# A change to a kernel

A Trainium2 kernel in raw Bass. Each change is traced through the code before it is run; then its result is given, and at the end why.

## The inputs

From the reference program:

~~~python
kernel_name = 'mk_adaln_d1_jaxref_r8_50730a'
_drawn_inputs = setup_inputs
def setup_inputs(seed: int=0):
    np.random.seed(seed)
    _w = jnp.asarray
    def _L0_attn_setup():
        import jax, jax.numpy as jnp
        import numpy as np
        from jax import lax
        BLOCK_LEN = 128
        NEG_INF = -1000000000.0
        key = jax.random.key(seed)
        ks = jax.random.split(key, 8)
        N, L, Dm = (2, 1024, 512)
        W, H, dh = (128, 16, 64)
        s = lambda fan: 1.0 / np.sqrt(fan)
        return {'inputs': jax.random.normal(ks[0], (N, L, Dm), jnp.float32), 'conv_w': jax.random.normal(ks[1], (3, Dm, 3 * W), jnp.float32) * s(3 * Dm), 'conv_b': jnp.zeros((3 * W,), jnp.float32), 'wq': jax.random.normal(ks[2], (W, H, dh), jnp.float32) * s(W), 'bq': jnp.zeros((H, dh), jnp.float32), 'wk': jax.random.normal(ks[3], (W, H, dh), jnp.float32) * s(W), 'bk': jnp.zeros((H, dh), jnp.float32), 'wv': jax.random.normal(ks[4], (W, H, dh), jnp.float32) * s(W), 'bv': jnp.zeros((H, dh), jnp.float32), 'wo': jax.random.normal(ks[5], (H, dh, W), jnp.float32) * s(H * dh), 'bo': jnp.zeros((W,), jnp.float32), 'proj_w': jax.random.normal(ks[6], (W, Dm), jnp.float32) * s(W), 'proj_b': jnp.zeros((Dm,), jnp.float32)}
    _L0_attn_in = _L0_attn_setup()
    def _L0_ffn_setup():
        import jax, jax.numpy as jnp
        import numpy as np
        GROUP = 128
        key = jax.random.key(seed)
        k1, k2, k3 = jax.random.split(key, 3)
        B, S, IN, OUT = (4, 256, 512, 512)
        x = jax.random.normal(k1, (B, S, IN), dtype=jnp.float16)
        weight = jax.random.normal(k2, (OUT, IN), dtype=jnp.float16) * jnp.float16(0.02)
        scales = jax.random.uniform(k3, (OUT, IN // GROUP), dtype=jnp.float16, minval=0.5, maxval=1.5)
        return {'x': x, 'weight': weight, 'scales': scales}
    _L0_ffn_in = _L0_ffn_setup()
    _L0_c = _w((lambda *s: np.random.randn(*s).astype(np.float32) * 0.05)(2, 512))
    _L0_wmod = _w((lambda *s: np.random.randn(*s).astype(np.float32) * 0.05)(512, 6 * 512) * 512 ** (-0.5))
    _d = {'L0_attn_inputs': _L0_attn_in['inputs'], 'L0_attn_conv_w': _L0_attn_in['conv_w'], 'L0_attn_conv_b': _L0_attn_in['conv_b'], 'L0_attn_wq': _L0_attn_in['wq'], 'L0_attn_bq': _L0_attn_in['bq'], 'L0_attn_wk': _L0_attn_in['wk'], 'L0_attn_bk': _L0_attn_in['bk'], 'L0_attn_wv': _L0_attn_in['wv'], 'L0_attn_bv': _L0_attn_in['bv'], 'L0_attn_wo': _L0_attn_in['wo'], 'L0_attn_bo': _L0_attn_in['bo'], 'L0_attn_proj_w': _L0_attn_in['proj_w'], 'L0_attn_proj_b': _L0_attn_in['proj_b'], 'L0_ffn_weight': _L0_ffn_in['weight'], 'L0_ffn_scales': _L0_ffn_in['scales'], 'L0_c': _L0_c, 'L0_wmod': _L0_wmod}
    _x0 = _d['L0_attn_inputs']
    _d['L0_attn_inputs'] = jax.random.normal(jax.random.fold_in(jax.random.key(seed), 1), (2, 1024, 512), dtype=_x0.dtype)
    del _x0
    return _d
def setup_inputs(seed=0):
    import zlib
    import numpy as np
    out = dict(_drawn_inputs(seed))
    spreads = {'L0_attn_conv_b': (0.0, 0.3),
     'L0_attn_bq': (0.0, 0.8),
     'L0_attn_bk': (0.0, 0.8),
     'L0_attn_bv': (0.0, 0.327),
     'L0_attn_bo': (0.0, 0.329),
     'L0_attn_proj_b': (0.0, 0.314)}
    factors = {}
    for name, (base, spread) in spreads.items():
        noise = np.random.default_rng([zlib.crc32(name.encode()), seed]).standard_normal(out[name].shape)
        drawn = base * np.exp(spread * noise) if base else spread * noise
        out[name] = jnp.asarray(drawn.astype(out[name].dtype))
    for name, factor in factors.items():
        out[name] = (out[name] * factor).astype(out[name].dtype)
    return out
~~~

## The kernel

This version passes the check below. Parts that the changes do not touch are left out, as marked.

~~~python
from contextlib import ExitStack
import concourse.bass as bass
from concourse import mybir
F32 = mybir.dt.float32
F32R = mybir.dt.float32r
F16 = mybir.dt.float16
BF16 = mybir.dt.bfloat16
ALU = mybir.AluOpType
ACT = mybir.ActivationFunctionType
AX_X = mybir.AxisListType.X
P = 128
EPS = 1e-5
NEG_INF = -1.0e9
GATE_FLOOR = 0.25
def adaln_block(nc, x, conv_w, conv_b, wq, bq, wk, bk, wv, bv, wo, bo, proj_w, proj_b,
                ffn_w, ffn_s, c, wmod, out):
    NB, L, D = x.shape
# ... lines 18 to 20 left out
    DT = D // P
    GT = 512
    BLK = GT // P
    T = NB * L
    G = T // GT
# ... lines 26 to 28 left out
    UNITS = 2 * BLK
# ... lines 30 to 39 left out
    with ExitStack() as ctx:
        def sb(name, shape, dt=F32):
            return ctx.enter_context(nc.sbuf_tensor(name, shape, dt))
        def sem(name):
            return ctx.enter_context(nc.semaphore(name))
# ... lines 45 to 61 left out
        at = 0
# ... lines 63 to 79 left out
        mod_stage = [work[:, i * DT * D:(i + 1) * DT * D].rearrange("p (k n) -> p k n", k=DT) for i in range(2)]
        at = 2 * DT * D
        cw_raw = work[:, at:at + TAPS * DT * W3].rearrange("p (t k w) -> p t k w", t=TAPS, k=DT); at += TAPS * DT * W3
        wqkv_raw = work[:, at:at + 3 * HE].rearrange("p (m n) -> p m n", m=3); at += 3 * HE
        wo_raw = work[:, at:at + JT * W].rearrange("p (j w) -> p j w", j=JT); at += JT * W
        pw_raw = work[:, at:at + D]; at += D
        pb_rows = work[:, at:at + D]; at += D
        c_m3 = work[:, at:at + 2 * GH].rearrange("p (s i) -> p s i", s=2); at += 2 * GH
        assert at <= work.shape[1]
        at = 0
        qh = work[:, at:at + JT * GT].rearrange("p (j t) -> p j t", j=JT); at += JT * GT
        kh = work[:, at:at + JT * GT].rearrange("p (j t) -> p j t", j=JT); at += JT * GT
        vh = work[:, at:at + 2 * HE].rearrange("p (s n) -> p s n", s=2); at += 2 * HE
        prob = work[:, at:at + 2 * HU * P].rearrange("p (s h k) -> p s h k", s=2, h=HU); at += 2 * HU * P
        probT = work[:, at:at + 2 * HU * P].rearrange("p (s h k) -> p s h k", s=2, h=HU); at += 2 * HU * P
        assert at <= work.shape[1]
        cT = sb("cT", [P, 3 * T])
        xin = sb("xin", [P, BLK, D])
        xr = sb("xr", [P, BLK, D])
        w16 = xr[:, 2:4, :].bitcast(F16)
        spare = sb("spare", [P, 2, GT + 2])
        pw_tmp = xin[:, 0:NB, :]
        y16 = sb("y16", [P, 2, D], F16)
        gb_rows = sb("gb_rows", [P, NB * D])
        shift_rows = sb("shift_rows", [P, NB * D])
        pbga_rows = sb("pbga_rows", [P, NB * D])
        cx = [xr[:, 0:2, :].rearrange("p a n -> p (a n)"), shift_rows[:, :]]
# ... lines 107 to 120 left out
        by = sb("by", [P, 1])
# ... lines 122 to 130 left out
        halo_x = sb("halo_x", [2 * NB, D])
# ... lines 132 to 143 left out
        rows_in, halo_in, x_in, c_in = sem("rows_in"), sem("halo_in"), sem("x_in"), sem("c_in")
        cw_in = [sem(f"cw_in{d}") for d in range(DT)]
        mod_in = [sem("mod_in0"), sem("mod_in1")]
        wqkv_in, wo_in, pw_in, ffn_in, xr_in, out_sent = (sem("wqkv_in"), sem("wo_in"), sem("pw_in"), sem("ffn_in"),
                                                          sem("xr_in"), sem("out_sent"))
        ident_done, const_done, mask_done = sem("ident_done"), sem("const_done"), sem("mask_done")
        ccols_ready, ccols_done, cols_ready, cols_done, silu_exp, silu_step = (sem("ccols_ready"), sem("ccols_done"), sem("cols_ready"),
                                                                              sem("cols_done"), sem("silu_exp"), sem("silu_step"))
        mod_ready, modrow_done, modcol_ready, mod_done, gate_step = (sem("mod_ready"), sem("modrow_done"), sem("modcol_ready"),
                                                                     sem("mod_done"), sem("gate_step"))
        cusum_done, cuhi_done, culo_done = sem("cusum_done"), sem("cuhi_done"), sem("culo_done")
        whi_done, wlo_done = sem("whi_done"), sem("wlo_done")
        halo_step, halo_rstd, halo_ready = sem("halo_step"), sem("halo_rstd"), sem("halo_ready")
        ga_ready, ga_done, gb_ready, gb_done = sem("ga_ready"), sem("ga_done"), sem("gb_ready"), sem("gb_done")
        pwhi_done, pwlo_done = sem("pwhi_done"), sem("pwlo_done")
        w16_done, wt_ready, wt_done = sem("w16_done"), sem("wt_ready"), sem("wt_done")
        sel_done, sbhi_done, sblo_done, shiftrow_ready, shiftrow_done = (sem("sel_done"), sem("sbhi_done"), sem("sblo_done"),
                                                                         sem("shiftrow_ready"), sem("shiftrow_done"))
        shift_ready, shift_done, by_ready, by_done = sem("shift_ready"), sem("shift_done"), sem("by_ready"), sem("by_done")
        st1, ag1, var1, rstd1, xn_done = sem("st1"), sem("ag1"), sem("var1"), sem("rstd1"), sem("xn_done")
        cur1_done, t1_ready, h_done, halo_put = sem("cur1_done"), sem("t1_ready"), sem("h_done"), sem("halo_put")
        cx_done, cx_hid, cx_lod, c_m3_done, c_half = (sem("cx_done"), sem("cx_hid"), sem("cx_lod"), sem("c_m3_done"),
                                                        sem("c_half"))
        conv_tile, conv_ready, c_done = sem("conv_tile"), sem("conv_ready"), sem("c_done")
        cs_hid, cs_lod = sem("cs_hid"), sem("cs_lod")
        qk_ready, qk_act, qk_dve = sem("qk_ready"), sem("qk_act"), sem("qk_dve")
        v_ready, v_act = sem("v_ready"), sem("v_act")
        s_ready, max_done, exp_done, inv_done, norm_done = (sem("s_ready"), sem("max_done"), sem("exp_done"),
# ... lines 172 to 178 stand in the diff
        f_ready, y16_done, gy_done, out_ready = sem("f_ready"), sem("y16_done"), sem("gy_done"), sem("out_ready")
        Y16_FREE, OUT_FREE, C_FREE = BLK, 2, 3
        def f32(ap):
# ... lines 182 to 185 left out
        def s_bank(u, half):
            return bank[(2 * u + half) % 4]
# ... lines 188 to 193 left out
        def released(g, use):
            if use < 0:
                g, use = g - 1, use + USES
            if use < 2 * JT:
                return (qk_dve, qk_count(QK_DVE, g, use)) if use in QK_DVE else (qk_act, qk_count(QK_ACT, g, use))
# ... lines 199 to 210 stand in the diff
        def turn_bank(g, kind, n):
            turns, at = find_turn(g, kind, n)
            return bank[turns[at][2]]
        def turn_free(g, kind, n):
            turns, at = find_turn(g, kind, n)
            before = [t for t in turns[:at] if t[2] == turns[at][2]]
            if not before:
                before, g = [t for t in TURNS if t[2] == turns[at][2]], g - 1
            kind, n, _ = before[-1]
            if kind == "ffn":
                return y16_done, Y16_FREE + BLK * g + n + 1
            if kind == "probs":
                return pt_done, 2 * UNITS * (g + 1)
            done, of_group, each = {"out": (o_lod, UNITS, 1), "wo": (y_lod, 2, 1), "proj": (x1_done, BLK, 1),
                                    "norm": (h2_lod, 2 * DT, 2), "score": (exp_done, 2 * UNITS, 1)}[kind]
            return done, of_group * g + each * (n + 1)
        @block.sync
        def _(sp):
            sp.dma_start(c_rows[:, :], c.rearrange("b (k p) -> (b k) p", p=P)).then_inc(c_in, 16)
            for r in range(2):
                sp.dma_start(halo_x[NB * r:NB * (r + 1), :], x[:, GT - r, :]).then_inc(halo_in, 16)
            sp.dma_start(mod_stage[0], mod_rows[SCALE1]).then_inc(mod_in[0], 16)
            sp.dma_start(xin[:, :, :], x_rows[0]).then_inc(x_in, 16)
            sp.dma_start(mod_stage[1], mod_rows[SHIFT]).then_inc(mod_in[1], 16)
            for d in range(DT):
                sp.dma_start(cw_raw[:, :, d, :], conv_rows[:, :, d, :]).then_inc(cw_in[d], 16)
                if d == 0:
                    sp.dma_start(rows[R_CB:R_BQ, :], conv_b.rearrange("(m p) -> m p", p=P)).then_inc(rows_in, 16)
                    for at, bias in ((R_BQ, bq), (R_BK, bk), (R_BV, bv)):
                        sp.dma_start(rows[at:at + JT, :], bias.rearrange("h e -> (h e)").rearrange("(j p) -> j p", p=P)).then_inc(rows_in, 16)
                    sp.dma_start(rows[R_BO:NR, :], bo.rearrange("(a p) -> a p", a=1)).then_inc(rows_in, 16)
            for n, part in enumerate((GATE1, SHIFT2)):
                sp.wait_ge(mod_ready, n + 1)
                sp.dma_start(mod_stage[n], mod_rows[part]).then_inc(mod_in[n], 16)
            with sp.Fori(0, G - 1) as i:
                sp.wait_ge(t1_ready, i * DT + DT)
                sp.dma_start(xin[:, :, :], x_rows[i + 1]).then_inc(x_in, 16)
            for n, part in enumerate((SCALE2, GATE2)):
                sp.wait_ge(mod_ready, n + 3)
                sp.dma_start(mod_stage[n], mod_rows[part]).then_inc(mod_in[n], 16)
            sp.wait_ge(wt_ready, DT)
# ... lines 252 to 258 stand in the diff
                sp.wait_ge(out_sent, i * (16 * BLK) + 16 * BLK)
                sp.dma_start(xr[:, :, :], x_rows[i + 1]).then_inc(xr_in, 16)
            store(G - 1)
            sp.wait_ge(out_sent, 16 * BLK * G)
        @block.gpsimd
        def _(pool):
            nc.gpsimd.memset(ident[:, :], 0.0).then_inc(ident_done, 1)
            pool.wait_ge(ident_done, 1)
            nc.gpsimd.affine_select(out=ident[:, :], in_=ident[:, :], compare_op=ALU.not_equal, fill=1.0, base=0,
# ... lines 268 to 271 left out
            nc.gpsimd.memset(credit[:, 0:1], 0.0).then_inc(out_ready, OUT_FREE)
# ... lines 273 to 281 left out
            def edges(g, d):
                n = DT * g + d
                if not isinstance(g, int) or n >= 2:
                    pool.wait_ge(cx_done, 3 * n - 3)
                nc.gpsimd.tensor_copy(spare[:, d % 2, 0:GT + 2:GT + 1], halo[:, d, bass.ds(2 * g, 2)]).then_inc(halo_put, 1)
# ... lines 287 to 302 left out
            nc.gpsimd.affine_select(out=mask[:, :, :], in_=mask[:, :, :], compare_op=ALU.is_ge, fill=NEG_INF, base=0,
# ... lines 304 to 322 left out
            def normalise(g, u):
                for half in range(2):
                    n = 2 * UNITS * g + 2 * u + half + 1
                    pool.wait_ge(inv_done, n)
                    p = prob[:, u % 2, half * HB:(half + 1) * HB, :]
                    r = row_inv[:, u % 2, half * HB:(half + 1) * HB].unsqueeze(2).to_broadcast((P, HB, P))
                    nc.gpsimd.tensor_tensor(p, p, r, ALU.mult).then_inc(norm_done, 1)
            def residual_bias(g, b):
                pool.wait_ge(ga_done, NB)
                pool.wait_ge(xr_in, 16 * g + 16)
                nc.gpsimd.tensor_tensor(xr[:, b, :], xr[:, b, :], pbga_rows[:, bass.ds(g // GPB * D, D)],
                                        ALU.add).then_inc(xrb_done, 1)
            def final_add(g, b):
                pool.wait_ge(gy_done, BLK * g + b + 1)
                nc.gpsimd.tensor_tensor(xr[:, b, :], spare[:, b % 2, 0:D], xr[:, b, :], ALU.add).then_inc(out_ready, 1)
# ... lines 338 to 348 left out
            with pool.Fori(0, G - 1) as i:
                units(i)
                final_add(i, 0)
                final_add(i, 1)
                rsqrt(var2, rstd2, 2 * i + 2, 2, BLK)
                normalise(i + 1, 0)
                final_add(i, 2)
# ... lines 356 to 363 stand in the diff
            nc.scalar.copy(credit[:, 2:3], neg_half[:, 0:1]).then_inc(c_done, C_FREE)
            act.wait_ge(ccols_done, 1)
            nc.scalar.activation(silu[:, 0, :], c_cols[:, :], ACT.Exp, scale=-1.0).then_inc(silu_exp, 1)
# ... lines 367 to 382 left out
            def activations(g, d):
# ... lines 384 to 386 left out
                if not isinstance(g, int) or n >= 2:
                    act.wait_ge(cx_done, 3 * n - 3)
                act.wait_ge(t1_ready, n + 1)
                nc.scalar.activation(spare[:, d % 2, 1:GT + 1], bank[6 + d % 2][:, :], ACT.Identity,
                                     bias=cur1[:, 0, d, :], scale=cur1[:, 1, d, :]).then_inc(h_done, 1)
            def inputs_high(g, d):
# ... lines 393 to 395 left out
                elif not isinstance(g, int) and d == 0:
                    act.wait_ge(conv_tile, (DT - 1) * g)
                elif not isinstance(g, int):
# ... lines 399 to 419 left out
            for m, w in enumerate((wq, wk, wv)):
# ... lines 421 to 423 left out
            act.dma_start(pb_rows, proj_b.rearrange("(a d) -> a d", a=1).to_broadcast((P, D))).then_inc(pw_in, 16)
# ... lines 425 to 450 left out
            def split(g, m):
                if isinstance(g, int):
                    act.wait_ge(c_done, C_FREE + 3 * G)
                if not isinstance(g, int):
# ... lines 455 to 470 left out
            def exponentials(g, u):
                for half in range(2):
# ... lines 473 to 479 stand in the diff
                        ins = nc.scalar.activation(prob[:, u % 2, k, :], s[:, h, :], ACT.Exp,
                                                   bias=neg_max[:, u % 2, k:k + 1], accum_out=row_sum[:, u % 2, k:k + 1])
                    ins.then_inc(exp_done, 1)
            def o_high(g, u):
                act.wait_ge(o_ready, UNITS * g + u + 1)
                if u == 4:
                    act.wait_ge(wo_ready, 2 * g + 1)
                nc.scalar.copy(oT_hi[:, HB * (u % 2):HB * (u % 2 + 1), (u // 2 % 2) * P:(u // 2 % 2 + 1) * P],
                               heads_of(turn_bank(g, "out", u))).then_inc(o_hid, 1)
            def y_high(g, k):
                act.wait_ge(wo_ready, 2 * g + k + 1)
                act.wait_ge(by_done, 1)
                nc.scalar.activation(yT_hi[:, 2 * P * k:2 * P * (k + 1)], turn_bank(g, "wo", k)[:, 0:2 * P], ACT.Identity,
                                     bias=by[:, 0:1]).then_inc(y_hid, 1)
            def h2_high(g, n):
                act.wait_ge(cur2_done, g + 1)
                act.wait_ge(t2_ready, 4 * g + n + 1)
                for e in range(2):
                    d = 2 * (n % 2) + e
                    nc.scalar.activation(h2_hi[:, d, n // 2 * 2 * P:(n // 2 + 1) * 2 * P],
                                         turn_bank(g, "norm", n)[:, e * 2 * P:(e + 1) * 2 * P], ACT.Copy,
                                         scale=cur2[:, 0, d, :]).then_inc(h2_hid, 1)
            def units(g, ahead=None):
# ... lines 503 to 512 stand in the diff
                def fill(*tiles):
                    for t in tiles:
                        qk_out(ahead, t)
                split(ahead, 2)
                fill(0, 1)
# ... lines 518 to 528 stand in the diff
                split(0, m)
            for t in QK_ACT:
                qk_out(0, t)
                if t in (8, 11):
                    for d in ((0, 1), (2, 3))[t == 11]:
                        act.wait_ge(wt_ready, d + 1)
                        nc.scalar.copy(wT[:, d, :], bank[6 + d % 2][:, :].bitcast(F16)[:, 0:D]).then_inc(wt_done, 1)
            act.wait_ge(shiftrow_ready, 1)
            nc.scalar.copy(shift_row[:, :], bank[5][0:2 * NB, :]).then_inc(shiftrow_done, 1)
            for b in range(NB):
                act.wait_ge(shift_ready, b + 1)
                nc.scalar.copy(shift_rows[:, b * D:(b + 1) * D], bank[6 + b][:, :]).then_inc(shift_done, 1)
# ... lines 541 to 544 left out
            for b in range(NB):
                act.wait_ge(ga_done, NB + b + 1)
                nc.scalar.copy(pw_hi[:, b * D:(b + 1) * D], pw_tmp[:, b, :]).then_inc(pwhi_done, 1)
# ... lines 548 to 557 left out
            act.wait_ge(pt_ready, 2 * UNITS * G)
            act.wait_ge(o_ready, UNITS * G - 2)
            nc.scalar.copy(probT[:, (UNITS - 1) % 2, HB:HU, :], heads_of(bank[5])).then_inc(pt_done, 1)
            for u in range(5, UNITS):
                o_high(G - 1, u)
# ... lines 563 to 568 left out
        def _(dve):
# ... lines 570 to 573 left out
            nc.vector.tensor_scalar(silu[:, 1, :], silu[:, 0, :], 1.0, None, ALU.add).then_inc(silu_step, 1)
# ... lines 575 to 580 left out
            def norm_variance(g, st, ag, var, first=0, last=BLK):
# ... lines 582 to 586 left out
                nc.vector.tensor_scalar(vare[:, first:last], mv[:, first:last, 1], EPS, None, ALU.add).then_inc(var, 1)
# ... lines 588 to 603 left out
            nc.vector.tensor_scalar(halo_st[:, 8:9], halo_st[:, 7:8], EPS, None, ALU.add).then_inc(halo_step, 1)
# ... lines 605 to 608 left out
            def mod_part(n, part):
                dve.wait_ge(modcol_ready, n + 1)
                src = bank[6 + n % 2][:, 0:DT * NB].rearrange("p (k b) -> p k b", b=NB)
                if part in (SCALE1, SCALE2):
                    nc.vector.tensor_scalar(modT[:, part], src, 1.0, None, ALU.add).then_inc(mod_done, 1)
                elif part in (SHIFT, SHIFT2):
                    nc.vector.tensor_copy(modT[:, part], src).then_inc(mod_done, 1)
                else:
# ... lines 617 to 620 left out
                    nc.vector.tensor_scalar(gate_tmp[:, 1], gate_tmp[:, 1], -1.0, None, ALU.add).then_inc(gate_step, 1)
# ... lines 622 to 624 left out
            def weight_sums(d):
# ... lines 626 to 629 left out
                nc.vector.tensor_tensor(cu_sum[:, 0, :], cw_raw[:, 0, d, :], cw_raw[:, 2, d, :], ALU.add).then_inc(cusum_done, 1)
                dve.wait_ge(cusum_done, 3 * d + 1)
                nc.vector.tensor_tensor(cu_sum[:, 1, :], cu_sum[:, 0, :], cw_raw[:, 1, d, :], ALU.subtract).then_inc(cusum_done, 1)
                nc.vector.tensor_tensor(cu_sum[:, 0, :], cu_sum[:, 0, :], cw_raw[:, 1, d, :], ALU.add).then_inc(cusum_done, 1)
# ... lines 634 to 648 left out
            for k, (part, op, dst, a) in enumerate(((SCALE1, ALU.mult, halo_m[:, :, :, :], src),
                                                    (SHIFT, ALU.add, inner, halo_m[:, :, :, :]))):
# ... lines 651 to 653 left out
            def inputs(g, d):
# ... lines 655 to 657 left out
                if not isinstance(g, int) or n >= 2:
                    dve.wait_ge(cx_lod, n - 1)
                h, c4 = spare[:, d % 2, :], cx[d % 2]
                nc.vector.tensor_tensor(c4[:, 0:GT].rearrange("p (s i) -> p i s", s=2), h[:, 0:GT].rearrange("p (i s) -> p i s", s=2),
                                        h[:, 2:GT + 2].rearrange("p (i s) -> p i s", s=2), ALU.subtract).then_inc(cx_done, 1)
                nc.vector.tensor_tensor(c4[:, GT:GT + GH], h[:, 1:GT + 1:2], h[:, 2:GT + 2:2], ALU.add).then_inc(cx_done, 1)
                nc.vector.tensor_tensor(c4[:, GT + GH:2 * GT], h[:, 2:GT + 2:2], h[:, 1:GT + 1:2], ALU.subtract).then_inc(cx_done, 1)
            def conv_out(g):
                for m in range(3):
# ... lines 667 to 672 left out
                    nc.vector.tensor_tensor(c_mid[:, 0, :], m2, c_m3[:, m % 2, :], ALU.add).then_inc(c_half, 1)
                    nc.vector.tensor_tensor(c_mid[:, 1, :], m2, c_m3[:, m % 2, :], ALU.subtract).then_inc(c_half, 1)
                    dve.wait_ge(c_half, 6 * g + 2 * m + 2)
                    nc.vector.scalar_tensor_tensor(out=cT[:, bass.ds(GT * g + m * T, GT)].rearrange("p (i s) -> p s i", s=2),
                                                   in0=m1_m4, scalar=cols[:, R_CB + m:R_CB + m + 1], in1=c_mid,
                                                   op0=ALU.add, op1=ALU.add).then_inc(c_done, 1)
# ... lines 679 to 716 left out
            for b in range(NB):
                dve.wait_ge(ga_ready, b + 1)
                nc.vector.tensor_tensor(pbga_rows[:, b * D:(b + 1) * D], bank[6 + b][:, :], pb_rows, ALU.mult).then_inc(ga_done, 1)
# ... lines 720 to 723 left out
            nc.vector.tensor_tensor(sel[:, :], ident[0:2 * NB, 0:NB], ident[0:2 * NB, NB:2 * NB], ALU.add).then_inc(sel_done, 1)
# ... lines 725 to 729 left out
            def qk_out(g, t):
                dve.wait_ge(qk_ready, 2 * JT * g + t + 1)
                if t < JT:
                    nc.vector.tensor_scalar(qh[:, t, :], bank[t % 4][:, :], cols[:, R_BQ + t:R_BQ + t + 1], QSCALE,
                                            ALU.add, ALU.mult).then_inc(qk_dve, 1)
                else:
                    nc.vector.tensor_scalar(kh[:, t - JT, :], bank[t % 4][:, :], cols[:, R_BK + t - JT:R_BK + t - JT + 1], None,
                                            ALU.add).then_inc(qk_dve, 1)
            def maxima(g, u):
                for half in range(2):
                    dve.wait_ge(s_ready, 2 * UNITS * g + 2 * u + half + 1)
                    nc.vector.tensor_reduce(neg_max[:, u % 2, half * HB:(half + 1) * HB], heads_of(s_bank(u, half)),
                                            AX_X, ALU.max, negate=True).then_inc(max_done, 1)
            def inverses(g, u):
                for half in range(2):
# ... lines 745 to 753 stand in the diff
                                          heads_of(bank[4 + half])).then_inc(pt_done, 1)
            def o_low(g, u):
                dve.wait_ge(o_hid, UNITS * g + u + 1)
                js, ts = slice(HB * (u % 2), HB * (u % 2 + 1)), slice((u // 2 % 2) * P, (u // 2 % 2 + 1) * P)
                nc.vector.tensor_tensor(oT_lo[:, js, ts], heads_of(turn_bank(g, "out", u)), f32(oT_hi[:, js, ts]),
                                        ALU.subtract).then_inc(o_lod, 1)
            def y_low(g, k):
                dve.wait_ge(y_hid, 2 * g + k + 1)
                ts = slice(2 * P * k, 2 * P * (k + 1))
                nc.vector.scalar_tensor_tensor(out=yT_lo[:, ts], in0=turn_bank(g, "wo", k)[:, 0:2 * P], scalar=by[:, 0:1],
                                               in1=f32(yT_hi[:, ts]), op0=ALU.add, op1=ALU.subtract).then_inc(y_lod, 1)
            def residual(g, b):
                dve.wait_ge(pj_ready, BLK * g + b + 1)
                dve.wait_ge(xrb_done, BLK * g + b + 1)
                nc.vector.tensor_tensor(xr[:, b, :], turn_bank(g, "proj", b)[:, :], xr[:, b, :], ALU.add).then_inc(x1_done, 1)
                dve.wait_ge(x1_done, BLK * g + b + 1)
                norm_stats(xr, g, b, st2)
            def h2_low(g, n):
                dve.wait_ge(h2_hid, 2 * DT * g + 2 * n + 2)
                for e in range(2):
                    d, ts = 2 * (n % 2) + e, slice(n // 2 * 2 * P, (n // 2 + 1) * 2 * P)
                    nc.vector.scalar_tensor_tensor(out=h2_lo[:, d, ts], in0=turn_bank(g, "norm", n)[:, e * 2 * P:(e + 1) * 2 * P],
                                                   scalar=cur2[:, 0, d, :], in1=f32(h2_hi[:, d, ts]), op0=ALU.mult,
                                                   op1=ALU.subtract).then_inc(h2_lod, 1)
            def ffn_out(g, b):
                dve.wait_ge(f_ready, BLK * g + b + 1)
                nc.vector.tensor_tensor(y16[:, b % 2, :], turn_bank(g, "ffn", b)[:, :], shift_rows[:, bass.ds(g // GPB * D, D)],
                                        ALU.add).then_inc(y16_done, 1)
                dve.wait_ge(y16_done, Y16_FREE + BLK * g + b + 1)
                dve.wait_ge(out_ready, BLK * g + b + 1)
                nc.vector.tensor_tensor(spare[:, b % 2, 0:D], y16[:, b % 2, :], gb_rows[:, bass.ds(g // GPB * D, D)],
                                        ALU.mult).then_inc(gy_done, 1)
            def units(g, ahead=None):
                for u in range(2, UNITS):
                    maxima(g, u)
                    inverses(g, u - 1)
                    prob_columns(g, u - 2)
                    if 3 <= u < 7:
                        o_low(g, u - 3)
# ... lines 793 to 801 stand in the diff
                        qk_out(ahead, t)
                split(ahead, 2)
                o_low(g, 5)
                prob_columns(g, 7)
                residual(g, 0)
                residual(g, 1)
                norm_variance(g, st2, ag2, var2, 0, 2)
# ... lines 809 to 821 stand in the diff
                norm_variance(g, st2, ag2, var2, 2, BLK)
                fill(13)
                norm_apply(xr, rstd2, 2 * g + 2, xn2_done, 2, BLK)
# ... lines 825 to 827 left out
            nc.vector.tensor_scalar(by[:, :], bank[6][:, 0:1], cols[:, R_BO:R_BO + 1], None, ALU.add).then_inc(by_done, 1)
            for b in range(NB):
                dve.wait_ge(gb_ready, b + 1)
                nc.vector.tensor_copy(gb_rows[:, b * D:(b + 1) * D], bank[4 + b][:, :]).then_inc(gb_done, 1)
# ... lines 832 to 836 left out
            for b in range(NB):
                dve.wait_ge(pwhi_done, b + 1)
                nc.vector.tensor_tensor(pw_lo[:, b * D:(b + 1) * D], pw_tmp[:, b, :], f32(pw_hi[:, b * D:(b + 1) * D]),
                                        ALU.subtract).then_inc(pwlo_done, 1)
            with dve.Fori(0, G - 1) as i:
# ... lines 842 to 844 left out
                h2_low(i, 2)
                h2_low(i, 3)
                maxima(i + 1, 1)
                inverses(i + 1, 0)
                ffn_out(i, 2)
# ... lines 850 to 856 stand in the diff
            o_low(G - 1, 6)
            norm_apply(xr, rstd2, 2 * G - 1, xn2_done, 0, 2)
            o_low(G - 1, 7)
            h2_low(G - 1, 0)
            h2_low(G - 1, 1)
            y_low(G - 1, 1)
            residual(G - 1, 2)
            residual(G - 1, 3)
# ... lines 865 to 875 stand in the diff
            pe.wait_ge(ident_done, 2)
            nc.tensor.transpose(bank[6][:, 0:NC], c_rows[:, :], ident[0:NC, 0:NC]).then_inc(ccols_ready, 1)
# ... lines 878 to 895 left out
            def activations(g, d, i=None):
                n = DT * g + d
                pe.wait_ge(xn_done, BLK * g + BLK)
                if not isinstance(g, int) or n >= 2:
# ... lines 900 to 983 left out
            def bank_read(g, use):
                if use >= 0 or not (isinstance(g, int) and g == 0):
# ... lines 986 to 991 left out
                product3(bank[t % 4][:, :], wqkv_hi[:, m, js], wqkv_lo[:, m, js], cs_hi[:, m, :], cs_lo[:, m, :],
                         True, True).then_inc(qk_ready, 1)
# ... lines 994 to 1000 stand in the diff
                    pe.wait_ge(v_act, UNITS * g + u)
                ts, ns = slice(u // 2 * P, (u // 2 + 1) * P), slice(u % 2 * HE // 2, (u % 2 + 1) * HE // 2)
                product3(bank[4][:, :], cs_hi[:, 2, ts], cs_lo[:, 2, ts], wqkv_hi[:, 2, ns], wqkv_lo[:, 2, ns],
                         True, True).then_inc(v_ready, 1)
            def scores(g, u):
# ... lines 1006 to 1009 left out
                for half in range(2):
                    bank_read(g, 2 * JT + 2 * u + half - 4)
                    nc.tensor.matmul(s_bank(u, half)[:, :], ident_b[:, :], mask[:, :, :].rearrange("p h k -> p (h k)"),
                                     start=True, stop=False, skip_group_check=True)
                ts = slice(u // 2 * P, (u // 2 + 1) * P)
                for h in range(HB):
                    for half in range(2):
                        es, j = slice(half * E, (half + 1) * E), HB * (u % 2) + h
                        mm = nc.tensor.matmul(s_bank(u, half)[:, h * P:(h + 1) * P], qh[es, j, ts], kh[es, j, ts],
                                              start=False, stop=True, skip_group_check=True)
# ... lines 1020 to 1031 stand in the diff
            def my_turn(g, kind, n):
                pe.wait_ge(*turn_free(g, kind, n))
            def outputs(g, u):
                pe.wait_ge(pt_done, 2 * UNITS * g + 2 * u + 2)
                pe.wait_ge(v_act, UNITS * g + u + 1)
                my_turn(g, "out", u)
                for h in range(HB):
                    for half in range(2):
                        head = HU * (u % 2) + 2 * h + half
                        mm = nc.tensor.matmul(turn_bank(g, "out", u)[half * E:(half + 1) * E, h * P:(h + 1) * P],
                                              vh[:, u // 2 % 2, head * E:(head + 1) * E], probT[:, u % 2, half * HB + h, :],
                                              start=True, stop=True, skip_group_check=True)
                mm.then_inc(o_ready, 1)
            def out_product(g, k):
                pe.wait_ge(o_lod, UNITS * g + 4 * (k + 1))
                my_turn(g, "wo", k)
                for j in range(JT):
                    mm = product3(turn_bank(g, "wo", k)[:, 0:2 * P], wo_hi[:, j, :], wo_lo[:, j, :], oT_hi[:, j, :], oT_lo[:, j, :],
                                  j == 0, j == JT - 1)
                mm.then_inc(wo_ready, 1)
            def project(g, b):
                pe.wait_ge(pwlo_done, NB)
                pe.wait_ge(y_lod, 2 * g + b // 2 + 1)
                my_turn(g, "proj", b)
                ts, ds = slice(b * P, (b + 1) * P), bass.ds(g // GPB * D, D)
                product3(turn_bank(g, "proj", b)[:, :], yT_hi[:, ts], yT_lo[:, ts], pw_hi[:, ds], pw_lo[:, ds],
                         True, True).then_inc(pj_ready, 1)
            def norm_columns(g, n):
                pe.wait_ge(xn2_done, BLK * g + 2 * (n // 2) + 2)
                my_turn(g, "norm", n)
                for e in range(2):
                    d = 2 * (n % 2) + e
                    for r in range(2):
                        mm = nc.tensor.transpose(turn_bank(g, "norm", n)[:, (2 * e + r) * P:(2 * e + r + 1) * P],
                                                 xin[:, n // 2 * 2 + r, d * P:(d + 1) * P], ident[:, :])
                mm.then_inc(t2_ready, 1)
            def feed_forward(g, b):
                pe.wait_ge(h2_lod, 2 * DT * g + DT * (b // 2 + 1))
                my_turn(g, "ffn", b)
                for d in range(DT):
                    for half, h2 in enumerate((h2_hi, h2_lo)):
                        mm = nc.tensor.matmul(turn_bank(g, "ffn", b)[:, :], h2[:, d, b * P:(b + 1) * P], wT[:, d, :],
                                              start=(d == 0 and half == 0), stop=(d == DT - 1 and half == 1))
                mm.then_inc(f_ready, 1)
            def units(g):
                for u in range(2, UNITS):
                    scores(g, u)
                    values(g, u)
                    if u >= 3:
                        outputs(g, u - 3)
                    transpose_probs(g, u - 2)
                    if u == 7:
                        out_product(g, 0)
                transpose_probs(g, 6)
            def finish(g, ahead):
                def fill(*tiles):
                    for t in tiles:
                        qk_tile(ahead, t)
                fill(0, 1)
                outputs(g, 5)
                transpose_probs(g, 7)
                fill(2)
                project(g, 0)
# ... lines 1095 to 1107 stand in the diff
                project(g, 3)
                fill(11, 12, 13, 14, 15)
            pe.wait_ge(wlo_done, 4)
# ... lines 1111 to 1138 left out
            with pe.Fori(0, G - 1) as i:
# ... lines 1140 to 1145 left out
                scores(i + 1, 1)
                values(i + 1, 1)
                feed_forward(i, 2)
# ... lines 1149 to 1158 stand in the diff
            project(G - 1, 2)
            project(G - 1, 3)
            feed_forward(G - 1, 0)
# ... lines 1162 to 1185 left out
~~~

## The check

Each version is built for the chip and then run in the instruction-level simulator with its race detector on. The run must end, and the outputs must be finite and agree with the reference within bounds. A version can fail by a data race, a semaphore race, a deadlock, NaN or inf, wrong values, a read of memory that it has not written, or a refusal by the build. The simulator fills memory that was never written with NaN and refuses most reads of bytes that still belong to an earlier tile.

## Change 1, to the kernel above

~~~diff
--- before.py
+++ after.py
@@ -172,7 +172,7 @@
                                                             sem("inv_done"), sem("norm_done"))
         pt_ready, pt_done, o_ready, o_hid, o_lod = sem("pt_ready"), sem("pt_done"), sem("o_ready"), sem("o_hid"), sem("o_lod")
         wo_ready, y_hid, y_lod, pj_ready = sem("wo_ready"), sem("y_hid"), sem("y_lod"), sem("pj_ready")
-        xrb_done, x1_done = sem("xrb_done"), sem("x1_done")
+        xrb_done, x1_done, last_ready = sem("xrb_done"), sem("x1_done"), sem("last_ready")
         st2, ag2, var2, rstd2, xn2_done, cur2_done = (sem("st2"), sem("ag2"), sem("var2"), sem("rstd2"),
                                                       sem("xn2_done"), sem("cur2_done"))
         t2_ready, h2_hid, h2_lod = sem("t2_ready"), sem("h2_hid"), sem("h2_lod")
@@ -199,12 +199,14 @@
             return exp_done, 2 * UNITS * g + use - 2 * JT + 1
         TURNS = [(kind, n, 6 + at % 2) for at, (kind, n) in enumerate(
             [("out", 0), ("out", 1), ("out", 2), ("out", 3), ("out", 4), ("wo", 0), ("out", 5), ("proj", 0), ("proj", 1),
-             ("out", 6), ("norm", 0), ("norm", 1), ("out", 7), ("ffn", 0), ("wo", 1), ("ffn", 1), ("proj", 2), ("proj", 3),
+             ("out", 6), ("out", 7), ("norm", 0), ("norm", 1), ("wo", 1), ("ffn", 0), ("ffn", 1), ("proj", 2), ("proj", 3),
              ("norm", 2), ("norm", 3), ("ffn", 2), ("ffn", 3)])]
         assert len(TURNS) % 2 == 0
         LAST_TURNS = TURNS[:6] + [("score", 2 * UNITS - 4 + k, k) for k in range(4)] + [("probs", k, 4 + k) for k in range(2)] + [
-            ("proj", 0, 0), ("proj", 1, 1), ("out", 5, 6), ("out", 6, 7), ("out", 7, 6), ("norm", 0, 2), ("norm", 1, 3), ("wo", 1, 7),
+            ("proj", 0, 0), ("out", 5, 6), ("proj", 1, 1), ("out", 6, 7), ("out", 7, 6), ("norm", 0, 2), ("norm", 1, 3), ("wo", 1, 7),
             ("proj", 2, 0), ("proj", 3, 1), ("ffn", 0, 4), ("ffn", 1, 5), ("norm", 2, 2), ("norm", 3, 3), ("ffn", 2, 6), ("ffn", 3, 7)]
+        def halves(u):
+            return (0, 1) if u >= UNITS - 2 else (1, 0)
         def find_turn(g, kind, n):
             turns = LAST_TURNS if isinstance(g, int) and g == G - 1 else TURNS
             return turns, [t[:2] for t in turns].index((kind, n))
@@ -252,7 +254,10 @@
             sp.dma_start(xr[:, :, :], x_rows[0]).then_inc(xr_in, 16)
             def store(g):
                 for b in range(BLK):
-                    sp.wait_ge(out_ready, OUT_FREE + BLK * g + b + 1)
+                    if isinstance(g, int) and b >= 2:
+                        sp.wait_ge(last_ready, b - 1)
+                    else:
+                        sp.wait_ge(out_ready, OUT_FREE + BLK * g + b + 1)
                     sp.dma_start(out_rows[g, b], xr[:, b, :]).then_inc(out_sent, 16)
             with sp.Fori(0, G - 1) as i:
                 store(i)
@@ -356,8 +361,8 @@
                 final_add(i, 3)
             units(G - 1)
             rsqrt(var2, rstd2, 2 * G, 2, BLK)
-            for b in range(BLK):
-                final_add(G - 1, b)
+            final_add(G - 1, 0)
+            final_add(G - 1, 1)
         @block.scalar
         def _(act):
             act.wait_ge(const_done, 2)
@@ -473,7 +478,7 @@
                     n = 2 * UNITS * g + 2 * u + half + 1
                     act.wait_ge(max_done, n)
                     if u >= 2:
-                        act.wait_ge(pt_ready, 2 * UNITS * g + 2 * (u - 2) + half + 1)
+                        act.wait_ge(pt_ready, 2 * UNITS * g + 2 * (u - 2) + halves(u - 2).index(half) + 1)
                     s = heads_of(s_bank(u, half))
                     for h in range(HB):
                         k = half * HB + h
@@ -503,10 +508,10 @@
                 for u in range(2, UNITS):
                     values(g, u)
                     exponentials(g, u)
+                    if u >= 3:
+                        o_high(g, u - 3)
                     if u == 7:
                         y_high(g, 0)
-                    if u >= 3:
-                        o_high(g, u - 3)
                     if ahead is not None and u in (3, 5):
                         split(ahead, (u - 3) // 2)
             def finish(g, ahead):
@@ -518,11 +523,12 @@
                 o_high(g, 5)
                 fill(2, 3)
                 o_high(g, 6)
-                fill(4, 6)
+                fill(4)
+                o_high(g, 7)
+                fill(6)
                 h2_high(g, 0)
                 h2_high(g, 1)
                 fill(8)
-                o_high(g, 7)
                 y_high(g, 1)
                 fill(10, 11, 12, 14, 15)
             for m in range(3):
@@ -745,9 +751,9 @@
                     dve.wait_ge(exp_done, 2 * UNITS * g + 2 * u + half + 1)
                     nc.vector.reciprocal(row_inv[:, u % 2, half * HB:(half + 1) * HB],
                                          row_sum[:, u % 2, half * HB:(half + 1) * HB]).then_inc(inv_done, 1)
-            def prob_columns(g, u, halves=(0, 1)):
-                for half in halves:
-                    dve.wait_ge(pt_ready, 2 * UNITS * g + 2 * u + half + 1)
+            def prob_columns(g, u, both=True):
+                for at, half in enumerate(halves(u)[:2 if both else 1]):
+                    dve.wait_ge(pt_ready, 2 * UNITS * g + 2 * u + at + 1)
                     if u >= 2:
                         dve.wait_ge(o_ready, UNITS * g + u - 1)
                     nc.vector.tensor_copy(probT[:, u % 2, half * HB:(half + 1) * HB, :],
@@ -793,9 +799,9 @@
                     if ahead is not None and u in (3, 5):
                         split(ahead, (u - 3) // 2)
                 inverses(g, UNITS - 1)
+                o_low(g, 4)
                 prob_columns(g, 6)
                 y_low(g, 0)
-                o_low(g, 4)
             def finish(g, ahead):
                 def fill(*tiles):
                     for t in tiles:
@@ -809,13 +815,13 @@
                 o_low(g, 6)
                 fill(5)
                 norm_apply(xr, rstd2, 2 * g + 1, xn2_done, 0, 2)
+                o_low(g, 7)
                 fill(7)
                 h2_low(g, 0)
                 h2_low(g, 1)
                 fill(9)
-                o_low(g, 7)
+                y_low(g, 1)
                 ffn_out(g, 0)
-                y_low(g, 1)
                 ffn_out(g, 1)
                 residual(g, 2)
                 residual(g, 3)
@@ -850,7 +856,7 @@
                 ffn_out(i, 3)
             units(G - 1)
             residual(G - 1, 0)
-            prob_columns(G - 1, UNITS - 1, (0,))
+            prob_columns(G - 1, UNITS - 1, False)
             residual(G - 1, 1)
             norm_variance(G - 1, st2, ag2, var2, 0, 2)
             o_low(G - 1, 5)
@@ -865,11 +871,13 @@
             norm_variance(G - 1, st2, ag2, var2, 2, BLK)
             ffn_out(G - 1, 0)
             norm_apply(xr, rstd2, 2 * G, xn2_done, 2, BLK)
-            ffn_out(G - 1, 1)
             h2_low(G - 1, 2)
             h2_low(G - 1, 3)
-            ffn_out(G - 1, 2)
-            ffn_out(G - 1, 3)
+            ffn_out(G - 1, 1)
+            for b in range(2, BLK):
+                ffn_out(G - 1, b)
+                dve.wait_ge(gy_done, BLK * (G - 1) + b + 1)
+                nc.vector.tensor_tensor(xr[:, b, :], spare[:, b % 2, 0:D], xr[:, b, :], ALU.add).then_inc(last_ready, 1)
         @block.tensor
         def _(pe):
             pe.wait_ge(c_in, 16)
@@ -994,7 +1002,7 @@
             def values(g, u):
                 pe.wait_ge(cs_lod, 3 * g + 3)
                 if u >= 3:
-                    pe.wait_ge(pt_done, 2 * UNITS * g + 2 * u - 5)
+                    pe.wait_ge(pt_done, 2 * UNITS * g + 2 * (u - 3) + halves(u - 3).index(0) + 1)
                 elif u == 0 and not isinstance(g, int):
                     pe.wait_ge(pt_done, 2 * UNITS * g - 1)
                 elif u > 0:
@@ -1020,12 +1028,12 @@
                         if h == HB - 1:
                             mm.then_inc(s_ready, 1)
             def transpose_probs(g, u):
-                for half in range(2):
+                for at, half in enumerate(halves(u)):
                     pe.wait_ge(norm_done, 2 * UNITS * g + 2 * u + half + 1)
                     if half == 0:
                         pe.wait_ge(v_act, UNITS * g + min(u + 3, UNITS))
                     if u >= 1:
-                        pe.wait_ge(pt_done, 2 * UNITS * g + 2 * (u - 1) + half + 1)
+                        pe.wait_ge(pt_done, 2 * UNITS * g + 2 * (u - 1) + halves(u - 1).index(half) + 1)
                     for h in range(HB):
                         mm = nc.tensor.transpose(bank[4 + half][:, h * P:(h + 1) * P], prob[:, u % 2, half * HB + h, :], ident[:, :])
                     mm.then_inc(pt_ready, 1)
@@ -1095,13 +1103,14 @@
                 fill(3)
                 project(g, 1)
                 outputs(g, 6)
-                fill(4, 5, 6, 7)
+                fill(4, 5)
+                outputs(g, 7)
+                fill(6, 7)
                 norm_columns(g, 0)
                 norm_columns(g, 1)
                 fill(8, 9)
-                outputs(g, 7)
+                out_product(g, 1)
                 feed_forward(g, 0)
-                out_product(g, 1)
                 feed_forward(g, 1)
                 project(g, 2)
                 fill(10)
@@ -1149,10 +1158,11 @@
                 feed_forward(i, 3)
             units(G - 1)
             project(G - 1, 0)
+            outputs(G - 1, 5)
+            transpose_probs(G - 1, 7)
             project(G - 1, 1)
-            transpose_probs(G - 1, 7)
-            for u in range(5, UNITS):
-                outputs(G - 1, u)
+            outputs(G - 1, 6)
+            outputs(G - 1, 7)
             norm_columns(G - 1, 0)
             norm_columns(G - 1, 1)
             out_product(G - 1, 1)
~~~

### Trace

1. The hunks, in order.
- Semaphores: adds `last_ready`.
- `TURNS`/`LAST_TURNS`: `out 7` goes before `norm 0`, `wo 1` before `ffn 0`; in the last group `out 5` goes before `proj 1`. New `halves(u)`.
- `store`: the last group's blocks 2 and 3 wait on `last_ready`.
- Pool tail: only `final_add` 0 and 1.
- ACT: `exponentials` index of `pt_ready`; `o_high` before `y_high(0)`; `o_high(7)` earlier in `finish`.
- DVE: `prob_columns` order (banks 4, 5, `probT`, `pt_done`); `o_low(4)`, `o_low(7)` and `y_low(1)` earlier; the tail delays `ffn_out(1)` and adds two adds into `xr`.
- PE: `values` and `transpose_probs` wait indices; `outputs(7)` and `out_product(1)` earlier; tail reordered.

2. Constants: T = 2048, GT = 512, so G = 4, BLK = 4, UNITS = 8, HB = HU/2 by use. One added semaphore stays small against the 256 the Trainium skill gives a core, of which some are reserved. `halves(u)` is (1,0) for u = 0..5 and (0,1) for 6, 7.

3. Does each `pt_ready` and `pt_done` wait name the right half? PE increments `pt_ready` in `halves(u)` order, and DVE `prob_columns` waits `16g+2u+at+1` in the same order, so the count picks the same half. `exponentials(u)` overwrites `prob[:, u%2]` of unit u-2: half 0 waits 16g+2(u-2)+2 for u-2 <= 5, half 1 waits +1. Both match the transposes that read that half.

4. Bank 4 is shared by `values` and half 0. `values(3)` waits `halves(0).index(0)+1` = 2, so pt_done 16g+2, the second copy of unit 0, which is half 0. `values(7)` waits 16g+8+2 = 16g+10, half 0 of unit 4. For the next group `values(0)` waits 16g-1, the first copy of unit 7; `halves(7)` is (0,1), so that is half 0. This is why 7 keeps the old order. Transposes into bank 4 still wait `v_act` up to `min(u+3, UNITS)`.

5. Bank 5 and the crossover. Transposing unit 6 half 0 waits 12+... written out: 2*5+1+1 = 12; half 1 waits 2*5+0+1 = 11. Unit 5 was copied half 1 first (count 11), half 0 second (12). Unit 7 waits 13 and 14 with `halves(6)` = (0,1). All agree.

6. At u = 0 half 1 now goes first with no `pt_done` wait; could bank 5 still be in use? For g > 0, `outputs(g-1, 7)` already made PE wait pt_done 16g. For g = 0, `gb_rows` copies from `bank[4 + b]` on DVE; the removed precedence was `v_act`, an ACT count. A covering wait, in lines left out, is not the one moved. The ACT read of bank 5, `shift_row`, feeds a later PE product for `shift_ready`, whose wait lies in left-out lines, again ahead of the units.

7. Deadlock in `units`? At trip u PE waits for both copies of u-3. DVE makes them in trip u-1 after `maxima(u-1)` and `inverses(u-2)`, which need scores of trip u-1 and exponentials of trip u-2. Those exponentials need transposes of u-4, done by PE in trip u-2. `exponentials(u)` half 0 now waits for the second transpose of u-2, which needs `v_act` 8g+u+1; ACT runs `values(u)` just before. No cycle.

8. At u = 7 ACT `o_high(4)` waits `wo_ready` 2g+1, then `y_high(0)` waits the same. PE issues `out_product(0)` after `outputs(4)` and `transpose_probs(5)`; it needs o_lod 8g+4, given by `o_low(3)` in DVE trip 6. DVE then stands at `o_low(4)` for o_hid 5, and PE's product is not waiting on DVE's later `prob_columns(6)`. The overwrite of `oT_lo` slot for unit 4 follows o_hid, hence `wo_ready`.

9. Turn order against PE order in `finish`. The table gives out5 6, proj0 7, proj1 6, out6 7, out7 6, norm0 7, norm1 6, wo1 7, ffn0 6, ffn1 7, proj2 6, proj3 7, norm2 6, norm3 7, ffn2 6, ffn3 7. PE issues exactly that order. Waits: out7 needs x1_done 4g+2; norm0 o_lod 8g+7; norm1 o_lod 8g+8; wo1 h2_lod 8g+2; ffn0 h2_lod 8g+4; ffn1 y_lod 2g+2; proj2 and proj3 y16_done. Each count names the last reader of that bank, and the wrap entries ffn2 and ffn3 are unchanged.

10. Do the queues run through in `finish`? DVE: `residual(1)` gives x1_done 2, so `outputs(7)` runs; `o_low(6)`; tile 5, which PE issued before `outputs(7)`; `o_low(7)` needs ACT `o_high(7)`, preceded there by tile 4 only, also issued earlier. Then tile 7 (PE after `outputs(7)`), h2 parts 0 and 1, tile 9, `y_low(1)`. ACT reaches `y_high(1)` after tile 8; PE has issued 8 and 9 before `out_product(1)`. PE's `ffn 1` waits y_lod, which DVE gives ahead of `ffn_out(0)`. With `y_low(1)` left behind `ffn_out(1)` that would lock; the diff moved it ahead.

11. Tile banks: 8 reuses bank 0 of tile 4 (ACT), 9 reuses bank 1 of tile 5 (DVE), 10 tile 6, 11 tile 7, all evacuated earlier on their engines. Orders within `qk_act` and `qk_dve` are unchanged.

12. Last group. PE: project 0, outputs 5, transposes 7, project 1, outputs 6, 7. out5 on bank 6 waits o_lod 8g+5 from DVE `units`. `prob_columns(7, False)` copies half 0 after pt_ready 31+... corrected in general form: 16G-1, and o_ready 8G-2, which is outputs 5. ACT copies half 1 from bank 5 after pt_ready 16G and the same o_ready. Outputs 7 waits pt_done 16G and o_lod for unit 5; ACT `o_high(5)` and DVE `o_low(5)` come without needing it.

13. Two engines increment `pt_done` there; can a wait be met by either? Outputs 6 waits 16(G-1)+14, which PE already observed at transpose 7 half 1, before ACT may increment. Later waits need 16G, both increments. Closed.

14. The new DVE adds. `ffn_out(3)` waits out_ready 4(G-1)+4 = 16. Credit 2, loop 12, Pool adds 0 and 1 give exactly 16. `ffn_out(2)` needs 15. So `spare` slots are free and no wait starves. The add follows a wait on `gy_done` 4(G-1)+b+1, which covers the DVE read after write that the Trainium skill says an in-order Vector queue does not make safe. `xr[:, b]` comes from `residual`, waited by `x1_done`. Operands are fp32 in SBUF at partition 0.

15. `store(G - 1)` has an int g: blocks 0 and 1 wait 15 and 16 on `out_ready`, blocks 2 and 3 wait `last_ready` 1 and 2. The loop passes a register and keeps the old path. `out_sent` still reaches 16*4*4.

16. `ffn_out(1)` after `h2_low(3)`: norm 2 and 3 use banks 2 and 3, ffn1 bank 5, ffn2 bank 6 after o_lod, ffn3 bank 7 after y_lod. None waits on `y16_done` in the tail, so whatever order the left-out PE lines have among them, no cycle arises from this move. Pool's `rsqrt` for 2G comes before its adds, as `norm_apply` needs.

17. Nothing fails in the printed lines. The riskiest new access is the reversed half order on bank 4, closed by `halves(u - 3).index(0) + 1`; next the tail add, closed by its `gy_done` wait and the exact out_ready total of 16. The forecast is a pass, with small doubt left for the first trip on bank 5.

Verdict before the run: it passes the check (chance of passing: 88 in 100).

### Result

The version passed the check.

## Why change 1 passed

A near version failed with a semaphore race:

~~~text
SemaphoreRace: DVE (I-2041) increments semaphore 208:out_ready from 16 to 17 and is not ordered after SP (I-152)'s wait for it >= 16, which can be met by Pool (I-481) (incremented it to 16) and also by this update: on hardware the wait may pass after either.
~~~

From that version to this one (the hunks that bear on the fault; 12 others are left out):

~~~diff
--- before.py
+++ after.py
@@ -173,5 +173,5 @@
         pt_ready, pt_done, o_ready, o_hid, o_lod = sem("pt_ready"), sem("pt_done"), sem("o_ready"), sem("o_hid"), sem("o_lod")
         wo_ready, y_hid, y_lod, pj_ready = sem("wo_ready"), sem("y_hid"), sem("y_lod"), sem("pj_ready")
-        xrb_done, x1_done = sem("xrb_done"), sem("x1_done")
+        xrb_done, x1_done, last_ready = sem("xrb_done"), sem("x1_done"), sem("last_ready")
         st2, ag2, var2, rstd2, xn2_done, cur2_done = (sem("st2"), sem("ag2"), sem("var2"), sem("rstd2"),
                                                       sem("xn2_done"), sem("cur2_done"))
@@ -253,5 +255,8 @@
             def store(g):
                 for b in range(BLK):
-                    sp.wait_ge(out_ready, OUT_FREE + BLK * g + b + 1)
+                    if isinstance(g, int) and b >= 2:
+                        sp.wait_ge(last_ready, b - 1)
+                    else:
+                        sp.wait_ge(out_ready, OUT_FREE + BLK * g + b + 1)
                     sp.dma_start(out_rows[g, b], xr[:, b, :]).then_inc(out_sent, 16)
             with sp.Fori(0, G - 1) as i:
@@ -867,10 +873,10 @@
             norm_apply(xr, rstd2, 2 * G, xn2_done, 2, BLK)
             h2_low(G - 1, 2)
+            h2_low(G - 1, 3)
             ffn_out(G - 1, 1)
-            h2_low(G - 1, 3)
             for b in range(2, BLK):
                 ffn_out(G - 1, b)
                 dve.wait_ge(gy_done, BLK * (G - 1) + b + 1)
-                nc.vector.tensor_tensor(xr[:, b, :], spare[:, b % 2, 0:D], xr[:, b, :], ALU.add).then_inc(out_ready, 1)
+                nc.vector.tensor_tensor(xr[:, b, :], spare[:, b % 2, 0:D], xr[:, b, :], ALU.add).then_inc(last_ready, 1)
         @block.tensor
         def _(pe):
~~~

The riskiest place is completion signalling for the last group's blocks 2 and 3, because their final add moves from Pool to DVE. In the near version DVE's add ended in `.then_inc(out_ready, 1)`, a semaphore Pool was also incrementing. `store` waits for block 1 at OUT_FREE + BLK * 3 + 1 + 1 = 2 + 12 + 2 = 16, the message's `wait for it >= 16`. Pool brings the count to 16 with `final_add(G - 1, 1)`, and DVE then takes it to 17. DVE had itself waited on `out_ready`, but in `ffn_out(G - 1, 2)` only for 15, so nothing ordered its increment after SP's wait or after Pool's increment to 16, and SP's wait could be met by either. The rule behind the message: an increment that can also meet a wait must be ordered after it or after the increments that the wait counted.

Here the add ends in `.then_inc(last_ready, 1)`, and `store` uses `sp.wait_ge(last_ready, b - 1)`, waits of 1 and 2 that in the printed code only DVE increments meet. On `out_ready`, Pool's two last adds reach exactly 16, and DVE only waits there. In the passing kernel before the change, Pool made all four final adds, so a single engine incremented after the credit. The read of `spare` is ordered by `dve.wait_ge(gy_done, BLK * (G - 1) + b + 1)`.

On a chip. No chip run of this version is shown, and a pass in the simulator leaves that open.

The trace in hindsight. The forecast was right. A remark in step 10 is false; the verdict does not rest on it. Steps 14 and 15 hold the deciding facts: the total of 16 on `out_ready`, and blocks 2 and 3 on `last_ready`. They check counts and starvation, but do not ask why a separate semaphore is needed; step 13 asks that question only of `pt_done`, and answers it soundly. Step 17 ranks bank 4 as the riskiest access and passes over the semaphore. Steps 6 and 16 rest partly on left-out lines: the first trip on bank 5, and the tail's PE order. The pass settles both for the simulator only. Step 10's remark on `y_low(1)` is false: before the diff it stood between `ffn_out(0)` and `ffn_out(1)`, not behind `ffn_out(1)`. In that old place it would not lock: from PE `ffn_out(0)` needs only `feed_forward(0)`, which waits for `h2_lod` and not `y_lod`, so DVE would still reach `y_low(1)` and release `feed_forward(1)`.

To carry over. When the final step of some blocks moves to another engine, check every wait on the semaphore it signals: an increment by the new engine that could also meet a wait meetable by the old engine without it, and is ordered neither after that wait nor after the increments it counted, is a semaphore race. Here a semaphore incremented by the new engine alone avoids it.
